# Modulated attention, recurrent coupling, routed experts, second attention and slot routing

A Trainium2 kernel in Tile, and a series of changes to it. Each change is traced through the code, then its result is given.

The activations stay in `X`, a `[128, 4096]` SBUF tile holding 32 sequences of 128 tokens, worked in eight chunks of 512 columns. The first phase runs 16 half-chunks `h` of four units `b`. `Staggered(0, 3, 4, 5)` issues `scores`, `turned`, `values` and `projected` of different units in one step, and from `h == 6` on a `twisted` cycle is woven into most half-chunks. TensorE writes eight PSUM banks handed out in the order `AABBBCCC`, ScalarE evaluates the functions in program order through `act`, and VectorE and GpSimd do the elementwise work. Tile orders each reader after its writer and gives a pool slot to a new tile only when the old tile's accesses are done. A second phase runs experts, a second attention and slot routing with two more pools.

## The inputs

The reference program's inputs, by name, type and shape:

~~~text
x: float32 [32, 128, 128]
cond_1024: float32 [32, 128]
L0_cond_weight: float32 [128, 128]
L0_attn_W_qkv: float32 [128, 3072]
L0_attn_W_out: float32 [1024, 128]
L0_cond2_W_f: float32 [128, 128]
L0_cond2_b_f: float32 [128]
L0_cond2_W_i: float32 [128, 128]
L0_cond2_b_i: float32 [128]
L0_cond2_W_h: float32 [128, 128]
L0_cond2_b_h: float32 [128]
L0_ffn_cn_w1: float32 [128, 128]
L0_ffn_cn_b1: float32 [128]
L0_ffn_cn_w2: float32 [128, 64]
L0_ffn_cn_b2: float32 [64]
L0_ffn_cn_w3: float32 [64, 32]
L0_ffn_cn_b3: float32 [32]
L0_ffn_cn_w4: float32 [32, 1]
L0_ffn_cn_b4: float32 [1]
L0_ffn_gc_w1: float32 [128, 64]
L0_ffn_gc_b1: float32 [64]
L0_ffn_gc_w2: float32 [64, 32]
L0_ffn_gc_b2: float32 [32]
L0_ffn_gc_w3: float32 [32, 1]
L0_ffn_gc_b3: float32 [1]
L0_ffn_adaptive_range: float32 [1]
L1_cond_gate_w: float32 [384, 4]
L1_cond_gate_b: float32 [4]
L1_cond_time_w: float32 [128, 8]
L1_cond_time_b: float32 [8]
L1_cond_ew1: float32 [4, 128, 512]
L1_cond_eb1: float32 [4, 512]
L1_cond_ew2: float32 [4, 512, 128]
L1_cond_eb2: float32 [4, 128]
L1_cond_sw1: float32 [128, 512]
L1_cond_sb1: float32 [512]
L1_cond_sw2: float32 [512, 128]
L1_cond_sb2: float32 [128]
L1_attn_Wq: float32 [128, 128]
L1_attn_bq: float32 [128]
L1_attn_Wk: float32 [128, 128]
L1_attn_bk: float32 [128]
L1_attn_Wv: float32 [128, 128]
L1_attn_bv: float32 [128]
L1_attn_gamma: float32 [128]
L1_attn_beta: float32 [128]
L1_cond2_base_layer: float32 [128, 128]
L1_cond2_w1: float32 [128, 128]
L1_cond2_b1: float32 [128]
L1_cond2_w2: float32 [128, 2048]
L1_cond2_b2: float32 [2048]
L1_cond2_ln_g: float32 [128]
L1_cond2_ln_b: float32 [128]
L1_ffn_slot_init: float32 [64, 128]
L1_ffn_w1: float32 [256, 64]
L1_ffn_b1: float32 [64]
L1_ffn_w2: float32 [64, 64]
L1_ffn_b2: float32 [64]
L1_ffn_tau: float32 [1]
L1_ffn_Wih: float32 [384, 128]
L1_ffn_Whh: float32 [384, 128]
L1_ffn_bih: float32 [384]
L1_ffn_bhh: float32 [384]
L1_ffn_wq: float32 [128, 32]
L1_ffn_bq: float32 [32]
L1_ffn_wk: float32 [128, 32]
L1_ffn_bk: float32 [32]
L1_ffn_wv: float32 [128, 128]
L1_ffn_bv: float32 [128]
L1_ffn_ln_g: float32 [128]
L1_ffn_ln_b: float32 [128]
L1_ffn_wvp: float32 [128, 128]
L1_ffn_bvp: float32 [128]
L1_ffn_wo: float32 [128, 128]
L1_ffn_bo: float32 [128]
~~~

## The kernel

This version passes the check below. Parts that the changes do not touch are left out, as marked.

~~~python
import math
from contextlib import ExitStack
import numpy as np
import concourse.bacc as bacc
import concourse.bass as bass
import concourse.tile as tile
from concourse import mybir
from concourse.bass_utils import run_bass_kernel_spmd
F32 = mybir.dt.float32
BF16 = mybir.dt.bfloat16
U32 = mybir.dt.uint32
I32 = mybir.dt.int32
AF = mybir.ActivationFunctionType
ALU = mybir.AluOpType
AX = mybir.AxisListType
P = 128
B = 32
S = 128
D = 128
NT = B * S
CB = 4
CH = CB * S
NCH = NT // CH
NEG = -1e30
IMM = -3.0e38
LH = S // 3
def _rows(a):
    a = np.asarray(a)
    out = np.zeros((P, a.shape[1]), np.float32)
    out[: a.shape[0]] = a
    return out
def _col(v):
    v = np.asarray(v)
    return v.reshape(v.shape[0], 1)
def _rep(v, n=P):
    v = np.asarray(v).reshape(1, -1)
    return np.broadcast_to(v, (n, v.shape[1]))
def _const_causal():
    q, k = np.arange(P)[:, None], np.arange(P)[None, :]
    return np.where(k <= q, 0.0, NEG).astype(np.float32)
def _const_twist():
    t = np.zeros((P, P), np.float32)
    for j in range(P):
        t[(j + 64) % P, j] = 1.0 if j < 32 or j >= 96 else -1.0
    return t
def _const_headmask():
    p, j = np.arange(P)[:, None] % 32 // 8, np.arange(4)[None, :]
    return np.where(p == j, 1.0 / math.sqrt(8.0), 0.0).astype(np.float32)
def _const_rankmask():
    p, j = np.arange(P)[:, None] // 8 % 4, np.arange(4)[None, :]
    return (p == j).astype(np.float32)
def _const_reset():
    r = np.ones((P, CH), np.float32)
    r[:, ::S] = 0.0
    return r
def _const_before():
    e, j = np.arange(4)[:, None], np.arange(4)[None, :]
    return np.broadcast_to((j < e).astype(np.float32).reshape(1, 16), (2 * CB, 16))
EW = 512 + 512 + 4 + 1 + S
# ... lines 60 to 72 left out
def _packs(i):
# ... lines 74 to 78 left out
    base = [
        ("ident", np.eye(P, dtype=np.float32)),
        ("causal", _const_causal()),
        ("cond_w", g("L0_cond_weight")),
        ("condT", cond.T),
# ... lines 84 to 92 left out
        ("cn_b2", _col(np.tile(n0("cn_b2"), 2))),
        ("cn_b3", _col(np.tile(n0("cn_b3"), 2))),
# ... lines 95 to 109 left out
        ("f_b1", _col(np.tile(f("b1"), 2))),
# ... lines 111 to 127 left out
    mix = [
# ... lines 129 to 134 left out
        ("cn_w3", np.tile(n0("cn_w3"), (2, 1))),
        ("cn_w4", np.tile(np.broadcast_to(n0("cn_w4"), (32, P)), (2, 1))),
# ... lines 137 to 163 left out
    ffn = [
        ("f_w1a", f("w1")[:D]),
        ("f_w1b", np.tile(f("w1")[D:], (1, 2))),
        ("f_w2", np.tile(f("w2"), (2, 1))),
# ... lines 168 to 181 left out
class Staggered:
    def __init__(self, *lags):
        self.lags, self.items, self.t = lags, [], 0
    def push(self, *stages):
        self.items.append(stages)
        self._step()
    def comes(self, *stages):
        self.items.append(stages)
    def stages(self, *ks):
        self._stages(ks)
    def newest(self):
        self._stages(range(1))
        self.t += 1
    def _stages(self, ks):
        for k in ks:
            n = self.t - self.lags[k]
            if 0 <= n < len(self.items) and k < len(self.items[n]) and self.items[n][k]:
                self.items[n][k]()
    def _step(self):
        self._stages(range(len(self.lags)))
        self.t += 1
    def flush(self):
        for _ in range(max(self.lags)):
            self._step()
def program(ctx, tc, out, xT, packs, where):
    nc = tc.nc
    pinned = []
    class Pinned:
        def __init__(self, engine, pinned):
            self.engine, self.pinned = engine, pinned
        def __getattr__(self, name):
            f = getattr(self.engine, name)
            def call(*args, **kwargs):
                ins = f(*args, **kwargs)
                return tc.keep_in_program_order(ins) if self.pinned else ins
            return call
    pinned_g = []
    V, T, G, A = Pinned(nc.vector, pinned), Pinned(nc.tensor, pinned), Pinned(nc.gpsimd, pinned_g), nc.scalar
    wpool = ctx.enter_context(tc.tile_pool(name="weights", bufs=1))
    psum = ctx.enter_context(tc.tile_pool(name="psum", bufs=1, space=bass.MemoryType.PSUM))
    small = ctx.enter_context(tc.tile_pool(name="small", bufs=1))
    loaded = {}
    def load(name, pool, eng):
        ap = packs[name]
        t = pool.tile([P, ap.shape[1]], F32, tag="w_" + name, name="w_" + name, bufs=1)
        n = ap.shape[1]
        step = 2048
        for c0 in range(0, n, step):
            c1 = min(n, c0 + step)
            eng.dma_start(t[:, c0:c1], ap[:, c0:c1])
        loaded[name] = t
    def w(name):
        pack, rows, c0, n = where[name]
        return loaded[pack][:rows, c0 : c0 + n]
    RING = "AABBBCCC"
    turn = {"all": 0, "scores": 0}
    short = []
    def bank(tag):
        return psum.tile([P, 512], F32, tag="ps" + tag, name="ps", bufs=RING.count(tag))
    def ps():
        if short:
            return bank("C")
        turn["all"] += 1
        return bank(RING[(turn["all"] - 1) % 8])
    def ps_scores():
        turn["scores"] += 1
        return bank(RING[(turn["scores"] - 1) % 5])
    def mm(out_, lhsT, rhs, start=True, stop=True):
        T.matmul(out_, lhsT=lhsT, rhs=rhs, start=start, stop=stop)
    def inner(ap, n):
        return ap.unsqueeze(2).to_broadcast([ap.shape[0], ap.shape[1], n])
    def outer(ap, n):
        return ap.unsqueeze(1).to_broadcast([ap.shape[0], n, ap.shape[1]])
    def tt(eng, out_, a, b, op):
        eng.tensor_tensor(out_, a, b, op)
    X = wpool.tile([P, NT], F32, tag="X", name="X")
    load("base", wpool, nc.sync)
    for g in range(NCH):
        (nc.sync if g % 2 else nc.scalar).dma_start(X[:, bass.ts(g, CH)], xT[:, bass.ts(g, CH)])
    def col(g):
        return X[:, bass.ts(g, CH)]
    def b3(ap):
        return ap.rearrange("p (b s) -> p b s", s=S)
    def halves(ap):
        return ap.rearrange("p (u t) -> p u t", u=2)
    ident = w("ident")
    ones = w("ones")
    causal = w("causal")
    condT = w("condT")
    def stile(shape, name):
        return small.tile(shape, F32, tag=name, name=name)
    def rstd_of(var, shape, name, eps):
        t = stile(shape, name)
        V.tensor_scalar(t, var, eps, None, ALU.add)
        A.activation(t, t, AF.Sqrt)
        V.reciprocal(t, t)
        return t
# ... lines 279 to 298 left out
    def act(*args, **kwargs):
        return tc.keep_in_program_order(A.activation(*args, **kwargs))
    silu_c = stile([P, B], "silu_c")
    mpool = ctx.enter_context(tc.tile_pool(name="mixs", bufs=2))
    left, right = ExitStack(), ExitStack()
    apool = left.enter_context(tc.tile_pool(name="a0", bufs=2))
    tpool = ctx.enter_context(tc.tile_pool(name="t2", bufs=2, side="right"))
    qpool = right.enter_context(tc.tile_pool(name="a0q", bufs=2, side="right"))
    load("attn0", qpool, nc.gpsimd)
    load("attn0o", apool, nc.gpsimd)
    load("mix", wpool, nc.sync)
    load("moe", wpool, nc.sync)
    load("attn1", wpool, nc.sync)
    load("ffn", wpool, nc.sync)
    load("lowr", qpool, nc.sync)
    w_qkv, w_out = w("w_qkv"), w("w_out")
    twice16 = wpool.tile([P, 2, P], BF16, tag="twice16", name="twice16")
    for u in range(2):
        V.tensor_copy(halves(twice16[:, u, :]), outer(ident[:, bass.ts(u, 64)], 2))
    bars16 = wpool.tile([P, P], BF16, tag="bars16", name="bars16")
    V.tensor_scalar(bars16, ident, NEG, None, ALU.mult)
    causal16 = qpool.tile([P, 2, 64], BF16, tag="causal16", name="causal16", bufs=1)
    V.tensor_copy(causal16, outer(causal[:, 0:64], 2))
    zeros = wpool.tile([P, S], F32, tag="zeros", name="zeros")
    G.memset(zeros, 0.0)
    def const(name, src, scale):
        t = stile([P, 1], name)
        V.tensor_scalar(t, src, scale, None, ALU.mult)
        return t
    hb3 = const("hb3", w("gc_b3"), 0.5)
    hb4 = const("hb4", w("cn_b4"), 0.5)
    ar7 = const("ar7", w("arange"), 0.7)
    ar3 = const("ar3", w("arange"), 0.3)
    hTs, qks, vs, oTs = {}, {}, {}, {}
    on_vector = []
    def modulated(g):
        bs = slice(g * CB, (g + 1) * CB)
        xs = qpool.tile([P, CH], F32, tag="xs", name="xs", bufs=1)
        tt(G, b3(xs), b3(col(g)), inner(ysT[:, bs], S), ALU.mult)
        p = ps()
        mm(p, w("cond_w"), xs)
        hTs[g] = qpool.tile([P, CH], F32, tag="hT", name="hT")
        tt(V, b3(hTs[g]), b3(p), inner(dT[:, bs], S), ALU.mult)
    def projections(h):
        g, u = h // 2, h % 2
        qks[h], vs[h] = {}, {}
        def qk(i):
            c0 = (4 * u + i // 2) * P + (i % 2) * 1024
            p = ps()
            mm(p, w_qkv[:, c0 : c0 + P], hTs[g])
            t = qpool.tile([P, CH], F32, tag="qk", name="qk", bufs=16)
            act(t, p, AF.Copy, scale=1.0 if i % 2 else 0.125)
            qks[h][i] = t
        def vv(b):
            c0 = 2048 + u * 512
            p = ps()
            mm(p, hTs[g][:, bass.ts(b, S)], w_qkv[:, c0 : c0 + 512])
            t = apool.tile([P, 8, 64], F32, tag="v", name="v", bufs=8)
            act(t, p.rearrange("p (h d) -> p h d", d=64), AF.Copy)
            o = apool.tile([P, 4, 64], F32, tag="vo", name="vo", bufs=8)
            nc.sync.dma_start(o[64:P], t[0:64, 4:8])
            vs[h][b] = t, o
        return [lambda i=i: qk(i) for i in range(8)] + [lambda b=b: vv(b) for b in range(4)]
    def unit(h, b):
        g = h // 2
        cs = bass.ts(b, S)
        q2 = slice(b * S, b * S + 64), slice(b * S + 64, b * S + S)
        at = {}
        if b == 0:
            oTs[h] = apool.tile([P, 4, CH], F32, tag="oT", name="oT")
        def scores():
            two = [ps()[:, 0 : 3 * S].rearrange("p (c k) -> p c k", k=192) for par in range(2)]
            for late in (1, 0):
                for slot in range(2):
                    for k in range(4):
                        par, side = k % 2, (k // 2 + k) % 2
                        r = slice(64 * par, 64 * par + 64)
                        i = 2 * slot + side
                        o = two[par][64 * side : 64 * side + 64, slot, slice(0, S) if late else slice(S, 192)]
                        mm(o, qks[h][2 * i][r, q2[late]], qks[h][2 * i + 1][r, cs if late else q2[0]], start=bool(late) and slot == 0, stop=False)
            for par in range(2):
                mm(two[par][:, :, 64:192], twice16[:, 0, :], outer(causal16.rearrange("p u k -> p (u k)"), 2), start=False)
            s = apool.tile([P, 6, S], F32, tag="s_sb", name="s_sb", bufs=5)
            m6 = apool.tile([P, 2, 2, 3], F32, tag="s_max6", name="s_max6", bufs=5)
            nm = apool.tile([P, 2, 2], F32, tag="s_max", name="s_max", bufs=5)
            for par in range(2):
                V.tensor_reduce(m6[:, par], two[par].rearrange("p c (n k) -> p c n k", k=64), AX.X, ALU.max, negate=True)
                tt(V, nm[:, par], m6[:, par, :, 0], m6[:, par, :, 1], ALU.min)
                tt(V, s[:, 4:6, bass.ts(par, 64)], two[par][:, :, S:192], inner(m6[:, par, :, 2], 64), ALU.add)
                for slot in range(2):
                    act(s[:, 2 * par + slot], two[par][:, slot, 0:S], AF.Exp, bias=nm[:, par, slot : slot + 1])
            act(s[:, 4:6], s[:, 4:6], AF.Exp)
            sm = apool.tile([P, 8], F32, tag="s_sum", name="s_sum", bufs=5)
            late, early = s[:, 0:4], s[:, 4:6].rearrange("p c (n k) -> p (c n) k", k=64)
            if h == 2 * NCH - 1 and b >= CB - 2:
                V.tensor_reduce(sm[:, 0:4], late, AX.X, ALU.add)
                V.tensor_reduce(sm[:, 4:8], early, AX.X, ALU.add)
                V.reciprocal(sm, sm)
                tt(V, late, late, inner(sm[:, 0:4], S), ALU.mult)
                tt(G, early, early, inner(sm[:, 4:8], 64), ALU.mult)
            else:
                half = apool.tile([P, 4, 64], F32, tag="s_half", name="s_half")
                tt(G, half, late[:, :, 0:64], late[:, :, 64:128], ALU.add)
                part = apool.tile([P, 8, 32], F32, tag="s_part", name="s_part")
                tt(G, part[:, 0:4], half[:, :, 0:32], half[:, :, 32:64], ALU.add)
                tt(G, part[:, 4:8], early[:, :, 0:32], early[:, :, 32:64], ALU.add)
                V.tensor_reduce(sm, part, AX.X, ALU.add)
                V.reciprocal(sm, sm)
                tt(G, late, late, inner(sm[:, 0:4], S), ALU.mult)
                tt(G, early, early, inner(sm[:, 4:8], 64), ALU.mult)
            at["s"] = s
        def turned():
            pT = apool.tile([P, 6, S], F32, tag="pT", name="pT", bufs=3)
            p = ps()
            for i in range(4):
                T.transpose(p[:, bass.ts(i, S)], at["s"][:, i, :], ident)
            if on_vector:
                V.tensor_copy(pT[:, 0:4], b3(p))
            else:
                act(pT[:, 0:4], b3(p), AF.Copy)
            p = ps()
            for i in range(2):
                T.transpose(p[:, bass.ts(i, S)], at["s"][:, 4 + i, :], ident)
            V.tensor_copy(pT[:, 4:6], b3(p)[:, 0:2])
            at["pT"] = pT
        def values():
            p = ps()
            (v, vo), pT = vs[h][b], at["pT"]
            for late in (1, 0):
                for i in range(4):
                    slot, side = i // 2, i % 2
                    for par in range(2):
                        o = p[64 * par : 64 * par + 64, i * S + 64 * late : i * S + 64 * late + 64]
                        r = slice(0, P) if late else slice(64 * par, 64 * par + 64)
                        vh = v[r, 4 * par + i, :] if late or not par else vo[r, i, :]
                        mm(o, vh, pT[r, 2 * par + slot if late else 4 + slot, bass.ts(side, 64)])
            V.tensor_copy(oTs[h][:, :, cs], b3(p))
        def projected():
            u = h % 2
            p = ps()
            for m in range(4):
                mm(p, w_out[:, bass.ts(4 * u + m, D)], oTs[h][:, m, :], start=(m == 0), stop=(m == 3))
            tt(V, col(g), col(g), p, ALU.add)
        return [scores, turned, values] + ([projected] if b == CB - 1 else [])
    Fs = {}
    def recurrence(g, three):
        bs = slice(g * CB, (g + 1) * CB)
        F = mpool.tile([P, CH], F32, tag="F", name="F", bufs=3)
        I, C, R = three
# ... lines 448 to 467 left out
        for b in range(CB):
            cs = bass.ts(b, S)
            V.tensor_tensor_scan(C[:, cs], F[:, cs], zeros, condT[:, g * CB + b : g * CB + b + 1], ALU.mult, ALU.add)
            V.tensor_tensor_scan(
                b3(R)[:, b, ::-1], b3(F)[:, b, ::-1], zeros, 1.0, ALU.mult, ALU.add
            )
        tt(G, I, I, R, ALU.mult)
# ... lines 475 to 478 left out
    def twisted(g0, cyc, turned):
# ... lines 480 to 483 left out
        def first():
            at["h1"] = []
            for g in gs:
                p = ps()
                mm(p, w("cn_w1"), Fs[g])
                h1 = mpool.tile([P, CH], F32, tag="h1", name="h1")
                act(h1, p, AF.Gelu, bias=w("cn_b1"))
                at["h1"].append(h1)
            if cyc == 0:
                gct = mpool.tile([P, nb], F32, tag="gct", name="gct")
                for k, g in enumerate(gs):
                    V.tensor_reduce(gct[:, k * CB : (k + 1) * CB], b3(Fs[g]), AX.X, ALU.add)
                V.tensor_scalar(gct, gct, 1.0 / S, None, ALU.mult)
                p = ps()
                mm(p[:64, :nb], w("gc_w1"), gct)
                at["g1"] = mpool.tile([64, nb], F32, tag="g1", name="g1")
                act(at["g1"], p[:64, :nb], AF.Gelu, bias=w("gc_b1"))
        def second():
            p = ps()
            for k in range(2):
                mm(p[64 * k : 64 * k + 64], w("cn_w2"), at["h1"][k])
            at["h2"] = mpool.tile([P, CH], F32, tag="h2", name="h2", bufs=1)
            act(at["h2"], p, AF.Gelu, bias=w("cn_b2"))
            if cyc == 0:
                p = ps()
                mm(p[:32, :nb], w("gc_w2"), at["g1"])
                at["g2"] = mpool.tile([32, nb], F32, tag="g2", name="g2")
                act(at["g2"], p[:32, :nb], AF.Gelu, bias=w("gc_b2"))
        def third():
# ... lines 513 to 516 left out
            at["h3"] = mpool.tile([64, CH], F32, tag="h3", name="h3", bufs=1)
            act(at["h3"], p[:64], AF.Gelu, bias=w("cn_b3"))
            if cyc == 0:
                p = ps()
                mm(p[:, :nb], w("gc_w3"), at["g2"])
                tg = mpool.tile([P, nb], F32, tag="tg", name="tg")
                act(tg, p[:, :nb], AF.Tanh, bias=hb3, scale=0.5)
                cBs[g0] = mpool.tile([P, nb], F32, tag="cB", name="cB")
                V.tensor_scalar(cBs[g0], tg, ar7, 0.1, ALU.mult, ALU.add)
        def fourth():
            two = [ps(), ps()]
            for k in range(2):
                r = slice(32 * k, 32 * k + 32)
                mm(two[k], w("cn_w4")[r], at["h3"][r])
            at["th"] = []
            for k, g in enumerate(gs):
                th = mpool.tile([P, CH], F32, tag="th", name="th")
                act(th, two[k], AF.Tanh, bias=hb4, scale=0.5)
                at["th"].append(th)
            at["TF"] = turned
            if cyc == 0:
# ... lines 538 to 540 left out
        def coupled():
            for k, g in enumerate(gs):
                th = at["th"][k]
                cB = cBs[g0][:, k * CB : (k + 1) * CB]
                V.scalar_tensor_tensor(b3(th), b3(th), ar3, inner(cB, S), ALU.mult, ALU.add)
                F, TF = Fs[g], at["TF"][k]
                if cyc < 2:
                    v = mpool.tile([P, CH], F32, tag="h1", name="v")
                    tt(G if short else V, v, th, F, ALU.mult)
                tt(V, th, th, TF, ALU.mult)
                tt(G if k else V, F, F, th, ALU.add)
                if cyc < 2:
                    tt(V if cyc == 0 else G, turned[k], TF, v, ALU.subtract)
                if cyc == 2:
                    tt(G, col(g), col(g), Fs[g], ALU.add)
        return [first, second, third, fourth, coupled]
    picks = {}
    table = packs["expert"].rearrange("p (e c) -> (p e) c", e=4)
    def routed(g0):
        nb = 2 * CB
        bs = slice(g0 * CB, g0 * CB + nb)
        def rt(shape, name, dt=F32):
            return mpool.tile(shape, dt, tag="r_" + name, name="r_" + name, bufs=1)
        if not short:
            yield
            yield
        seg = rt([P, 3, nb], "seg")
        x3 = X[:, g0 * CH : (g0 + 2) * CH].rearrange("p (b s) -> p b s", s=S)
        for k, (s0, s1) in enumerate(((0, LH), (LH, 2 * LH), (2 * LH, S))):
            V.tensor_reduce(seg[:, k, :], x3[:, :, s0:s1], AX.X, ALU.add)
        agg = rt([P, 3, nb], "agg")
        tt(V, agg[:, 1, :], seg[:, 0, :], seg[:, 2, :], ALU.add)
# ... lines 573 to 597 left out
        eq = rt([nb, 4, 4], "eq")
        tt(V, gt, outer(gl, 4), inner(gl, 4), ALU.is_gt)
        tt(V, eq, outer(gl, 4), inner(gl, 4), ALU.is_equal)
        tt(V, eq, eq, w("before").rearrange("p (e j) -> p e j", j=4), ALU.mult)
        tt(V, gt, gt, eq, ALU.add)
# ... lines 603 to 613 left out
        hotx = rt([nb, 2, 4], "hotx")
        tt(V, hotx, hot, outer(w("experts"), 2), ALU.mult)
        V.tensor_reduce(pick[:, 0:2], hotx, AX.X, ALU.add)
        tt(V, hotx, hot, outer(gl, 2), ALU.mult)
        V.tensor_reduce(pick[:, 2:4], hotx, AX.X, ALU.add)
        wd = rt([nb, 4, nb], "wd")
        tt(V, wd, inner(pick, nb), outer(ident[:nb, :nb], 4), ALU.mult)
        yield
        yield
        p = ps()
        mm(p[:, : 4 * nb], ones[:nb, :], wd.rearrange("p e b -> p (e b)"))
        rows = small.tile([P, 2, nb], U32, tag=f"rows{g0}", name="rows")
# ... lines 626 to 629 left out
    def prepared():
        p = ps()
        mm(p[:, :B], w("a_w1"), aeT)
        ah = stile([P, B], "ah")
        act(ah, p[:, :B], AF.Gelu, bias=w("a_b1"))
        p = ps()
        for k in range(16):
            mm(p[:, bass.ts(k, B)], w("a_w2")[:, bass.ts(k, P)], ah)
        xab = mpool.tile([P, CH], F32, tag="h1", name="xab").rearrange("p (k b r) -> p k b r", k=2, r=8)
        for k in range(2):
            tt(
                V,
                xab[:, k].rearrange("p b r -> p r b"),
                p[:, bass.ts(k, 256)].rearrange("p (r b) -> p r b", b=B),
                inner(w("a_b2")[:, 8 * k : 8 * k + 8], B),
                ALU.add,
            )
        p = ps()
        for i in range(2):
            for k in range(2):
                T.transpose(
                    p[:, bass.ts(2 * i + k, P)], xab[:, i, 16 * k : 16 * k + 16, :].rearrange("p b r -> p (b r)"), ident
                )
        V.tensor_copy(xabT, p.rearrange("p (i k d) -> p i k d", k=2, d=P))
        smean = stile([P, 1], "smean")
        V.tensor_reduce(smean, w("f_slotT"), AX.X, ALU.add)
        V.tensor_scalar(smean, smean, 1.0 / NS, None, ALU.mult)
        p = ps()
        mm(p[:, 0:1], w("f_w1b"), smean)
        tt(V, cb1, p[:, 0:1], w("f_b1"), ALU.add)
        V.tensor_scalar(itau, w("f_tau"), -1.0, None, ALU.mult)
        tt(V, itau, itau, w("f_tau"), ALU.max)
        V.tensor_scalar(itau, itau, 0.1, None, ALU.add)
        V.reciprocal(itau, itau)
        V.tensor_scalar(b2t, w("f_b2"), itau, None, ALU.mult)
        tt(V, bg, w("f_bih"), w("f_bhh"), ALU.add)
        p = ps()
        for k in range(3):
            mm(p[:, bass.ts(k, NS)], w("f_whh")[:, bass.ts(k, P)], w("f_slotT"))
        for k in range(2):
            V.tensor_scalar(gh[:, k], p[:, bass.ts(k, NS)], bg[:, k : k + 1], None, ALU.add)
        V.tensor_scalar(ghn, p[:, 2 * NS : 3 * NS], w("f_bhh")[:, 2:3], 0.5, ALU.add, ALU.mult)
        p = ps()
        mm(p[:, :P], w("f_wvpT"), w("f_wo"))
        V.tensor_copy(wvo, p[:, :P])
        bx = stile([P, P], "cw2")
        V.tensor_scalar(bx, ones, w("f_bvp"), None, ALU.mult)
        p = ps()
        mm(p[:, :P], bx, w("f_wo"))
        tt(V, bvo, p[:, :P], w("f_bo"), ALU.add)
    NS = 64
# ... lines 681 to 690 left out
    NH = 2 * NCH
    modulated(0)
    for piece in projections(0):
        piece()
    pipe = Staggered(0, 3, 4, 5)
    turned = {}
    running = []
    for h in range(NH):
        pieces = projections(h + 1) if h + 1 < NH else []
        for b in range(CB):
            k = h - 6
            cycle = b == 2 and 0 <= k < NH - 7 and k % 4 < 3
            work = []
            if cycle:
                if k % 4 == 0:
                    turned = [tpool.tile([P, CH], F32, tag="t2", name="tw") for _ in range(2)]
                work = twisted(2 * (k // 4), k % 4, turned)
                work[0]()
                pipe.comes(*unit(h, b))
                on_vector.append(True)
                pipe.stages(1)
                on_vector.pop()
            else:
                pipe.push(*unit(h, b))
            for gen in list(running):
                if next(gen, gen) is gen:
                    running.remove(gen)
            if b == 1 and h >= 3 and h % 2 == 1:
                gen = recurrence((h - 3) // 2, [apool.tile([P, CH], F32, tag="rec%d" % i, name="rec", bufs=1) for i in range(3)])
                next(gen)
                running.append(gen)
            if b == 0 and h % 2 == 0 and h + 2 < NH:
                modulated(h // 2 + 1)
            if h == NH - 1 and b == 2:
                pinned_g.append(True)
            if b == 3 and k >= 0 and k % 4 == 2:
                running.append(routed(2 * (k // 4)))
            for i in range(3):
                if pieces:
                    pieces[3 * b + i]()
                if work:
                    if i == 0:
                        pipe.stages(2, 3)
                    work[i + 1]()
            if work:
                pinned.append(True)
                pipe.newest()
                work[4]()
                pinned.pop()
                if h == NH - 2:
                    prepared()
    right.close()
    xpool = ctx.enter_context(tc.tile_pool(name="l1x", bufs=1, side="right", reuse_waits="tile"))
    pool = None
    hmask = w("hmask")
    V1 = []
    def rest_opened():
        nonlocal pool
        left.close()
        pool = ctx.enter_context(tc.tile_pool(name="l1", bufs=1, reuse_waits="tile"))
        for i in range(2):
            v = pool.tile([P, 2 * CB, 8, 32], F32, tag=f"v{i}", name="v1")
            G.memset(v[:, :, :, 8:32], 0.0)
            G.memset(v[:, :, :, 8:9], 1.0)
            V1.append((v, pool.tile([P, CB, 8, 32], F32, tag=f"vo{i}", name="v1o")))
    XMs, Rs, MVs, prep = {}, {}, {}, {}
    known = set()
    short.append(True)
    def experts(g):
        xm = XMs[g] = xpool.tile([P, CH], F32, tag="xm", name="xm", bufs=3)
        rows, wB = picks[g - g % 2]
        at = {}
        def fetch(i):
            b, r = i // 2, i % 2
            k = g % 2 * CB + b
            ew = at["ew", i] = xpool.tile([P, EW], F32, tag="ew", name="ew", bufs=5)
            G.indirect_dma_start(ew, None, table, bass.IndirectOffsetOnAxis(ap=rows[:, r, k : k + 1], axis=0))
        def shared_in(k):
            p = bank("B")
            mm(p, w("sw1")[:, bass.ts(k, P)], col(g))
            hid = at["hid", k] = xpool.tile([P, CH], F32, tag="he", name="hid", bufs=5)
            act(hid, p, AF.Gelu_apprx_tanh, bias=w("sb1")[:, k : k + 1])
        def shared_out(k):
            hid = at["hid", k]
            if k == 0:
                at["p"] = bank("A")
            mm(at["p"], w("sw2")[:, bass.ts(k, D)], hid, start=(k == 0), stop=(k == 3))
            if k == 3:
                act(xm, at["p"], AF.Identity, bias=w("sb2"))
        def chosen_in(i):
            if ("ew", i) not in at:
                fetch(i)
            ew = at["ew", i]
            p = bank("B")
            for j in range(4):
                mm(p[:, bass.ts(j, S)], ew[:, bass.ts(j, P)], col(g)[:, bass.ts(i // 2, S)])
            he = at["he", i] = xpool.tile([P, 4, S], F32, tag="he", name="he", bufs=5)
            for j in range(4):
                act(he[:, j, :], p[:, bass.ts(j, S)], AF.Gelu_apprx_tanh, bias=ew[:, 1024 + j : 1025 + j])
        def chosen_out(i):
            b, r = i // 2, i % 2
            k = g % 2 * CB + b
            cs = bass.ts(b, S)
            if i % 4 == 0:
                at["y"] = bank("A")
# ... lines 796 to 799 left out
            t = xpool.tile([P, S], F32, tag="ye", name="ye", bufs=3)
            V.scalar_tensor_tensor(t, y, ew[:, 1028:1029], ew[:, 1029:EW], ALU.add, ALU.mult)
            V.scalar_tensor_tensor(xm[:, cs], t, wB[:, r, k : k + 1], xm[:, cs], ALU.mult, ALU.add)
        ins = [lambda k=k: shared_in(k) for k in range(4)] + [lambda i=i: chosen_in(i) for i in range(8)]
        outs = [lambda k=k: shared_out(k) for k in range(4)] + [lambda i=i: chosen_out(i) for i in range(8)]
        return ins, outs, [lambda i=i: fetch(i) for i in range(8)]
    def attention_inputs(g):
        xm = XMs[g]
        vf = mpool.tile([P, CB, D], F32, tag="h3", name="vf", bufs=1)
        qm = pool.tile([P, CB], F32, tag="qm", name="qm", bufs=2)
        for k in range(2):
            p = ps()
            p3 = p[:, : 2 * (D + 1)].rearrange("p (b d) -> p b d", d=D + 1)
            for e in range(2):
                mm(p3[:, e], xm[:, bass.ts(2 * k + e, S)], w("wv"))
            tt(V, vf[:, 2 * k : 2 * k + 2], p3[:, :, 0:D], outer(w("bv"), 2), ALU.add)
            V.tensor_scalar(qm[:, 2 * k : 2 * k + 2], p3[:, :, D], 0.0, None, ALU.not_equal)
        mask16 = pool.tile([P, CB, S], BF16, tag="mask16", name="mask16", bufs=2)
# ... lines 818 to 820 left out
        qT = pool.tile([P, CH], F32, tag="qT", name="qT", bufs=2)
        pk = ps()
        mm(pk, w("wk"), xm)
        kT = pool.tile([P, CH], F32, tag="kT", name="kT", bufs=2)
# ... lines 825 to 827 left out
        MVs[g] = pool.tile([P, CB, 2], F32, tag="mv", name="mv", bufs=2)
# ... lines 829 to 831 left out
        for b in range(CB):
            mm(p[:, bass.ts(b, S)], mask16[:, b, :], bars16)
        tt(V, mask16, b3(p), outer(causal, CB), ALU.add)
        yield
        p = ps()
        for b in range(CB):
            T.transpose(p[:, bass.ts(b, S)], xm[:, bass.ts(b, S)], ident)
        R = Rs[g] = pool.tile([P, CB, D], F32, tag="R", name="R", bufs=2)
        act(R, b3(p), AF.Copy)
        yield
        v, vo = V1[g % 2]
# ... lines 843 to 845 left out
    def attention(g, b):
        cs = bass.ts(b, S)
        q2 = slice(b * S, b * S + 64), slice(b * S + 64, b * S + S)
        qT, kT, mask16, qm = prep[g]
        at = {}
        def masks(hg):
            if hg == 0:
                at["km"] = pool.tile([P, 4, S], F32, tag="km", name="km")
                tt(G, at["km"], outer(kT[:, cs], 4), inner(hmask, S), ALU.mult)
                at["p"] = []
            p = ps_scores()
            mm(p[:, 0 : 2 * S], twice16[:, 1, :], outer(mask16[:, b], 2), stop=False)
            mm(p[:, 2 * S : 3 * S], twice16[:, 0, :], outer(mask16[:, b, 0:64], 2), start=False, stop=False)
            at["p"].append(p)
        def scores():
            for late in (1, 0):
                for hg in range(4):
                    r = slice(32 * hg, 32 * hg + 32)
                    for side in range(2):
                        p = at["p"][hg][64 * side : 64 * side + 64, 0 : 2 * S] if late else at["p"][hg][64 * side : 64 * side + 64, 2 * S : 3 * S]
                        keys = at["km"][r, 2 * side : 2 * side + 2, : S if late else 64]
                        mm(p, qT[r, q2[late]], keys, start=False, stop=not late)
        def highest(hg):
            if hg == 0:
                at["m6"] = pool.tile([P, 4, 6], F32, tag="s1m6", name="s1m6", bufs=2)
                at["nm"] = pool.tile([P, 4, 2], F32, tag="s1max", name="s1max", bufs=2)
            p = at["p"][hg][:, 0 : 3 * S].rearrange("p (c k) -> p c k", k=64)
            V.tensor_reduce(at["m6"][:, hg, :], p, AX.X, ALU.max, negate=True)
            if hg % 2:
                c = slice(hg - 1, hg + 1)
                tt(V, at["nm"][:, c], at["m6"][:, c, 0:4:2], at["m6"][:, c, 1:4:2], ALU.min)
        def weights(hg):
            if hg == 0:
                at["s"] = pool.tile([P, 12, S], F32, tag="s1", name="s1", bufs=2)
            for u in range(2):
                act(at["s"][:, 2 * hg + u, :], at["p"][hg][:, bass.ts(u, S)], AF.Exp, bias=at["nm"][:, hg, u : u + 1])
        def early(hg):
            p = at["p"][hg][:, 2 * S : 3 * S]
            tt(V, halves(at["s"][:, 8 + hg, :]), halves(p), inner(at["m6"][:, hg, 4:6], 64), ALU.add)
        def early_weights():
            if "e" not in at:
                act(at["s"][:, 8:12], at["s"][:, 8:12], AF.Exp)
            at["e"] = True
        def turned(c):
            p = at["t", c] = ps()
            for j in range(4):
                T.transpose(p[:, bass.ts(j, S)], at["s"][:, 4 * c + j, :], ident)
        def kept(c):
            if "pT" not in at:
                at["pT"] = pool.tile([P, 12, S], F32, tag="p1T", name="p1T", bufs=2)
            p = at["t", c]
            act(at["pT"][:, bass.ts(c, 4)], b3(p), AF.Copy)
        def values():
            p = at["v"] = ps()
            (v, vo), pT = V1[g % 2], at["pT"]
            for late in (1, 0):
                for hg in range(4):
                    for j in range(4):
                        side, u = j // 2, j % 2
                        o = p[32 * j : 32 * j + 32, hg * S + 64 * late : hg * S + 64 * late + 64]
                        r = slice(0, P) if late else slice(64 * u, 64 * u + 64)
                        k = 2 * hg + u if late else 8 + hg
                        vh = v[r, 2 * b + u, 2 * hg + side, :] if late or not u else vo[r, b, 2 * hg + side, :]
                        mm(o, vh, pT[r, k, 64 * side : 64 * side + 64])
        def valued():
            oS = mpool.tile([P, 4, S], F32, tag="th", name="oS")
            act(oS, b3(at["v"]), AF.Copy)
            at["o"] = oS
        def back():
            p = at["n"] = ps()
            for hg in range(4):
                T.transpose(p[:, bass.ts(hg, P)], at["o"][:, hg, :], ident)
        def sums():
            r = at["r"] = pool.tile([P, 16], F32, tag="rsum1", name="rsum1", bufs=2)
            V.reciprocal(r, at["n"].rearrange("p (h d) -> p h d", d=32)[:, :, 8])
        def normed():
            po = at["n"].rearrange("p (h d) -> p h d", d=32)
            o = pool.tile([P, 16, 8], F32, tag="o1", name="o1", bufs=2)
            V.scalar_tensor_tensor(o, po[:, :, 0:8], qm[:, b : b + 1], inner(at["r"], 8), ALU.mult, ALU.mult)
            Rb = Rs[g][:, b, :]
            tt(G, Rb, Rb, o.rearrange("p h d -> p (h d)"), ALU.add)
# ... lines 927 to 931 left out
    def moments(g, b):
        if (g, b) not in known:
            st = pool.tile([P, 6], F32, tag="st", name="st", bufs=2)
            V.bn_stats(st, Rs[g][:, b, :])
            V.bn_aggr(MVs[g][:, b, :], st)
        known.add((g, b))
    def root_of(var, name, eps):
        shape = [P, var.shape[1]]
        v, y, t = (pool.tile(shape, F32, tag=name + k, name=name, bufs=2) for k in "vyt")
        V.tensor_scalar(v, var, eps, None, ALU.add)
        V.tensor_scalar(t.bitcast(I32), v.bitcast(I32), 1, None, ALU.arith_shift_right)
        V.tensor_scalar(y.bitcast(I32), t.bitcast(I32), -1.0, float(0x5F3759DF), ALU.mult, ALU.add)
        for _ in range(3):
            tt(V, t, y, y, ALU.mult)
            V.scalar_tensor_tensor(t, t, -0.5, v, ALU.mult, ALU.mult)
            V.scalar_tensor_tensor(y, t, 1.5, y, ALU.add, ALU.mult)
        return y
    XCs, XNs, HSs, ALs, SIs, RZs, SNs, TKs, Ys, ATs = ({} for _ in range(10))
    W4 = CB * NS
    def s4(ap):
        return ap.rearrange("p (b s) -> p b s", s=NS)
    LWs = {}
    def layer_made(r):
        k, e = r // 2, slice(64 * (r % 2), 64 * (r % 2) + 64)
        rb = mpool.tile([P, CB, S], F32, tag="h3", name="rb", bufs=1)
        tt(G, rb[e], outer(xabT[e, 1, k, :], CB), inner(w("umask")[e], S), ALU.mult)
        yield
        two = [ps(), ps()]
        for i in range(2):
            e = slice(64 * (r % 2) + 32 * i, 64 * (r % 2) + 32 * i + 32)
            mm(two[i], xabT[e, 0, k, :], rb[e].rearrange("p b s -> p (b s)"))
        for i in range(2):
            lw = LWs[2 * r + i] = mpool.tile([P, CB, D], F32, tag="h1", name="lw")
            tt(V, lw, b3(two[i]), outer(w("a_base"), CB), ALU.add)
    def after_attention(g, alone=False):
        R, mv = Rs[g], MVs[g]
# ... lines 968 to 970 left out
        nm = pool.tile([P, CB], F32, tag="nmr", name="nmr", bufs=2)
# ... lines 972 to 984 left out
        xc = XCs[g] = mpool.tile([P, CH], F32, tag="F", name="xc", bufs=3)
# ... lines 986 to 994 left out
        xn = XNs[g] = pool.tile([P, CB, D + 1], F32, tag="xn", name="xn", bufs=2)
        G.memset(xn[:, :, D : D + 1], 1.0)
        p = ps()
        for b in range(CB):
            T.transpose(p[:, bass.ts(b, S)], xc[:, bass.ts(b, S)], ident)
        act(xn[:, :, 0:D], b3(p), AF.Copy)
    def hidden_alone(g):
        p = HSs[g, 0]
        HSs[g, 0] = mpool.tile([P, CH], F32, tag="h2", name="hs", bufs=1)
        act(HSs[g, 0][:NS], p[:NS], AF.Gelu, bias=cb1[:NS])
    def hidden(r):
        p = HSs[r]
        HSs[r] = mpool.tile([P, CH], F32, tag="h2", name="hs", bufs=1)
        act(HSs[r], p, AF.Gelu, bias=cb1)
    def routes_top(g):
# ... lines 1010 to 1015 left out
        two = tpool.tile([P, CH], F32, tag="t2", name="lg").rearrange("p (k b s) -> p k b s", k=2, s=NS)
# ... lines 1017 to 1019 left out
        m8 = pool.tile([P, CB, 8], F32, tag="m8", name="m8", bufs=2)
# ... lines 1021 to 1026 left out
    def routes_exp(*gs):
        for g in gs:
            lg, mr = ALs[g]
            act(lg, lg, AF.Exp)
    def routes(g):
        lg, mr = ALs[g]
        tt(V, lg, lg, mr, ALU.mult)
        sm = pool.tile([P, CB], F32, tag="smr", name="smr")
        V.tensor_reduce(sm, lg, AX.X, ALU.add)
        V.reciprocal(sm, sm)
        al = pool.tile([P, CB, NS], F32, tag="al", name="al", bufs=2)
# ... lines 1038 to 1046 left out
        rd = pool.tile([P, 2], F32, tag="rd", name="rd")
        V.tensor_scalar(rd, p3[:, :, D], 1e-8, None, ALU.add)
        V.reciprocal(rd, rd)
        si = pool.tile([P, 2, D], F32, tag="si", name="si")
# ... lines 1051 to 1054 left out
        alT = ATs[g] = pool.tile([P, 2, S], F32, tag="alT", name="alT", bufs=2)
# ... lines 1056 to 1060 left out
        siT = SIs[g] = pool.tile([P, W4], F32, tag="siT", name="siT", bufs=2)
        act(siT, p[:, :W4], AF.Copy)
    def slots_new(g):
# ... lines 1064 to 1068 left out
        rz = pool.tile([P, 2, W4], F32, tag="rz", name="rz", bufs=2)
# ... lines 1070 to 1078 left out
        n = pool.tile([P, W4], F32, tag="n", name="n", bufs=2)
# ... lines 1080 to 1084 left out
        sn = SNs[g] = pool.tile([P, W4], F32, tag="sn", name="sn", bufs=2)
# ... lines 1086 to 1089 left out
        for k, (wt, bt) in enumerate((("f_wq", "f_bq"), ("f_wk", "f_bk"))):
            mm(p[:32, bass.ts(k, W4)], w(wt), sn)
            t = pool.tile([32, W4], F32, tag=wt, name="slot_qk")
# ... lines 1093 to 1097 left out
        sv = pool.tile([64, CB, D], F32, tag="svs", name="svs", bufs=2)
# ... lines 1099 to 1107 left out
        m = pool.tile([P, 2], F32, tag="sl_max", name="sl_max", bufs=2)
        V.tensor_reduce(m, p3, AX.X, ALU.max)
        s = pool.tile([P, 2, NS], F32, tag="sl_s", name="sl_s", bufs=2)
        tt(V, s, p3, inner(m, NS), ALU.subtract)
        TKs[g] = s, m, sv
    def slots_exp(*gs):
        for g in gs:
            act(TKs[g][0], TKs[g][0], AF.Exp, scale=float(32 ** -0.5))
    def slots_told(g):
# ... lines 1117 to 1129 left out
        pT = pool.tile([64, 2, P], F32, tag="sl_pT", name="sl_pT")
        act(pT, p[:64, : 2 * P].rearrange("p (q s) -> p q s", s=P), AF.Copy)
        y = Ys[g] = pool.tile([P, 2, D], F32, tag="y", name="y", bufs=2)
        act(y, p[:, 2 * D :].rearrange("p (q d) -> p q d", d=D), AF.Copy)
        yield
        ot = mpool.tile([P, CB, D], F32, tag="h1", name="ot")
# ... lines 1136 to 1147 left out
        mv = pool.tile([P, 2, 2], F32, tag="ymv", name="ymv", bufs=2)
        for q in range(2):
            st = pool.tile([P, 6], F32, tag="st", name="st", bufs=2)
# ... lines 1151 to 1160 left out
        yT = pool.tile([P, 2 * P], F32, tag="yT", name="yT")
# ... lines 1162 to 1166 left out
        sv = pool.tile([P, 2, D], F32, tag="sv", name="sv")
# ... lines 1168 to 1179 left out
    def beta_added(g):
        G.tensor_scalar(col(g), col(g), w("beta"), None, ALU.add)
    TURN, NP = 24 + 2 * CB, NCH // 2
    END = TURN * NP
    plan = {}
    def at(i, f, *args):
        plan.setdefault(i, []).append((f, args))
    at(24, routed, NCH - 4)
    at(26, routed, NCH - 2)
    def first_pieces():
# ... lines 1190 to 1192 left out
        def tick():
            for gen in list(running):
                if next(gen, gen) is gen:
                    running.remove(gen)
        def several(*fs):
            for f in fs:
                f()
        def cycle(g0, cyc, turned, k, n):
            several(*ins[k : k + n])
            for i, f in enumerate(twisted(g0, cyc, turned)):
                several(f, *outs[k + i : min(k + i + 1, k + n)])
# ... lines 1204 to 1209 left out
        gen = recurrence(NCH - 1, [apool.tile([P, CH], F32, tag="rec%d" % i, name="rec", bufs=1) for i in range(3)])
# ... lines 1211 to 1216 left out
        last = [tpool.tile([P, CH], F32, tag="t2", name="tw") for _ in range(2)]
# ... lines 1218 to 1259 left out
        def do(it, name, *args):
            if it:
                it[name](*args)
# ... lines 1263 to 1301 left out
    def steps(i):
        for gen in list(running):
            if next(gen, gen) is gen:
                running.remove(gen)
        for f, args in plan.get(i, []):
            gen = f(*args)
            if gen is not None and next(gen, gen) is not gen:
                running.append(gen)
# ... lines 1310 to 1342 left out
def build(inputs):
# ... lines 1344 to 1355 left out
    args = {
        n: nc.dram_tensor(n, a.shape, mybir.dt.from_np(a.dtype), kind="ExternalInput").ap() for n, a in arrays.items()
    }
    out = nc.dram_tensor("out_x", (B, S, D), F32, kind="ExternalOutput").ap()
# ... lines 1360 to 1363 left out
def kernel(**inputs):
    nc, arrays = build(inputs)
    r = run_bass_kernel_spmd(nc, [arrays], core_ids=[0])
    return r.results[0]["out_x"]
~~~

## The check

Each version is built for the chip and then run in the instruction-level simulator with its race detector on. The run must end, and the outputs must be finite and agree with the reference within bounds. A version can fail by a data race (a PSUM bank conflict among them), a semaphore race, a deadlock, NaN or inf, wrong values, a read of memory that it has not written, or a refusal by the build. The simulator fills memory that was never written with NaN and refuses most reads of bytes that still belong to an earlier tile. Tile gives a tile its slot at its first write; tiles of one tag take their slots in the order in which the code first writes them, while other ready work may be reordered; a deadlock over slots is found when the kernel is built.

## Change 1, to the kernel above

~~~diff
--- before.py
+++ after.py
@@ -412,10 +412,7 @@
             p = ps()
             for i in range(4):
                 T.transpose(p[:, bass.ts(i, S)], at["s"][:, i, :], ident)
-            if on_vector:
-                V.tensor_copy(pT[:, 0:4], b3(p))
-            else:
-                act(pT[:, 0:4], b3(p), AF.Copy)
+            act(pT[:, 0:4], b3(p), AF.Copy)
             p = ps()
             for i in range(2):
                 T.transpose(p[:, bass.ts(i, S)], at["s"][:, 4 + i, :], ident)
~~~

The change removes the `on_vector` branch in `turned`, so the first four transposed blocks are always copied into `pT[:, 0:4]` by `act`. Two things are to be checked: whether that copy, held in ScalarE program order behind the Gelus of `first`, waits on nothing that a later `act` must produce, and whether both copies into `pT` are complete before `values` reads it.

On a cycle unit `work[0]()` issues the Gelus into `h1`, and `pipe.stages(1)` then runs `turned` for the unit three steps back. Each Gelu needs one of two `h1` slots. The holders before it are the `v` tiles, read inside the same `coupled`, or after `cyc == 2` the previous `h1` pair, read by that cycle's `second`. The copy needs four transposes of `at["s"]`, whose last writers stand in a `scores` call three steps earlier, and one of three `pT` slots. That slot belonged to the unit six steps back, which `values` read two steps ago. The transposes also wait for a `ps()` bank, and each earlier `ps()` tile in the printed code of this phase is read in the call that made it. Every wait of this `act` points to earlier code, so none points to a later `act`.

The copy fills blocks 0 to 3 and `V.tensor_copy` fills blocks 4 and 5, from two `ps()` tiles. `values` for this unit comes one step later: its late matmuls read block `2 * par + slot`, 0 to 3, and its early ones `4 + slot`. Both copies are traced before these reads of the same tile, so Tile makes TensorE wait for ScalarE and VectorE. `on_vector` is still filled and emptied, but nothing reads it.

Verdict: it passes the check.

Result: the version passed the check.

## Change 2, on top of change 1

~~~diff
--- before.py
+++ after.py
@@ -185,10 +185,9 @@
     def push(self, *stages):
         self.items.append(stages)
         self._step()
-    def comes(self, *stages):
+    def older(self, *stages):
         self.items.append(stages)
-    def stages(self, *ks):
-        self._stages(ks)
+        self._stages(range(1, len(self.lags)))
     def newest(self):
         self._stages(range(1))
         self.t += 1
@@ -317,8 +316,9 @@
         V.tensor_copy(halves(twice16[:, u, :]), outer(ident[:, bass.ts(u, 64)], 2))
     bars16 = wpool.tile([P, P], BF16, tag="bars16", name="bars16")
     V.tensor_scalar(bars16, ident, NEG, None, ALU.mult)
-    causal16 = qpool.tile([P, 2, 64], BF16, tag="causal16", name="causal16", bufs=1)
-    V.tensor_copy(causal16, outer(causal[:, 0:64], 2))
+    causal16 = qpool.tile([P, 3, 64], BF16, tag="causal16", name="causal16", bufs=1)
+    V.memset(causal16[:, 0], 0.0)
+    V.tensor_copy(causal16[:, 1:3], outer(causal[:, 0:64], 2))
     zeros = wpool.tile([P, S], F32, tag="zeros", name="zeros")
     G.memset(zeros, 0.0)
     def const(name, src, scale):
@@ -330,7 +330,6 @@
     ar7 = const("ar7", w("arange"), 0.7)
     ar3 = const("ar3", w("arange"), 0.3)
     hTs, qks, vs, oTs = {}, {}, {}, {}
-    on_vector = []
     def modulated(g):
         bs = slice(g * CB, (g + 1) * CB)
         xs = qpool.tile([P, CH], F32, tag="xs", name="xs", bufs=1)
@@ -375,9 +374,7 @@
                         r = slice(64 * par, 64 * par + 64)
                         i = 2 * slot + side
                         o = two[par][64 * side : 64 * side + 64, slot, slice(0, S) if late else slice(S, 192)]
-                        mm(o, qks[h][2 * i][r, q2[late]], qks[h][2 * i + 1][r, cs if late else q2[0]], start=bool(late) and slot == 0, stop=False)
-            for par in range(2):
-                mm(two[par][:, :, 64:192], twice16[:, 0, :], outer(causal16.rearrange("p u k -> p (u k)"), 2), start=False)
+                        mm(o, qks[h][2 * i][r, q2[late]], qks[h][2 * i + 1][r, cs if late else q2[0]], start=False, stop=not late and slot == 1)
             s = apool.tile([P, 6, S], F32, tag="s_sb", name="s_sb", bufs=5)
             m6 = apool.tile([P, 2, 2, 3], F32, tag="s_max6", name="s_max6", bufs=5)
             nm = apool.tile([P, 2, 2], F32, tag="s_max", name="s_max", bufs=5)
@@ -543,7 +540,7 @@
                 F, TF = Fs[g], at["TF"][k]
                 if cyc < 2:
                     v = mpool.tile([P, CH], F32, tag="h1", name="v")
-                    tt(G if short else V, v, th, F, ALU.mult)
+                    tt(G, v, th, F, ALU.mult)
                 tt(V, th, th, TF, ALU.mult)
                 tt(G if k else V, F, F, th, ALU.add)
                 if cyc < 2:
@@ -558,9 +555,6 @@
         bs = slice(g0 * CB, g0 * CB + nb)
         def rt(shape, name, dt=F32):
             return mpool.tile(shape, dt, tag="r_" + name, name="r_" + name, bufs=1)
-        if not short:
-            yield
-            yield
         seg = rt([P, 3, nb], "seg")
         x3 = X[:, g0 * CH : (g0 + 2) * CH].rearrange("p (b s) -> p b s", s=S)
         for k, (s0, s1) in enumerate(((0, LH), (LH, 2 * LH), (2 * LH, S))):
@@ -703,12 +697,7 @@
                     turned = [tpool.tile([P, CH], F32, tag="t2", name="tw") for _ in range(2)]
                 work = twisted(2 * (k // 4), k % 4, turned)
                 work[0]()
-                pipe.comes(*unit(h, b))
-                on_vector.append(True)
-                pipe.stages(1)
-                on_vector.pop()
-            else:
-                pipe.push(*unit(h, b))
+            (pipe.older if cycle else pipe.push)(*unit(h, b))
             for gen in list(running):
                 if next(gen, gen) is gen:
                     running.remove(gen)
@@ -720,22 +709,20 @@
                 modulated(h // 2 + 1)
             if h == NH - 1 and b == 2:
                 pinned_g.append(True)
+            if cycle and h == NH - 2:
+                prepared()
             if b == 3 and k >= 0 and k % 4 == 2:
                 running.append(routed(2 * (k // 4)))
             for i in range(3):
                 if pieces:
                     pieces[3 * b + i]()
                 if work:
-                    if i == 0:
-                        pipe.stages(2, 3)
                     work[i + 1]()
             if work:
                 pinned.append(True)
                 pipe.newest()
                 work[4]()
                 pinned.pop()
-                if h == NH - 2:
-                    prepared()
     right.close()
     xpool = ctx.enter_context(tc.tile_pool(name="l1x", bufs=1, side="right", reuse_waits="tile"))
     pool = None
~~~

The change widens `causal16`, edits the score and mask matmuls, runs older pipeline stages together through `older`, puts `v` on GpSimd, drops yields in `routed`, and calls `prepared` earlier. Two things are to be checked: whether each `two[par]` bank is opened by a `start=True` matmul and receives `causal16` before it is reduced, and whether `xab` can take its `h1` slot before `second` is issued.

Ahead of the first `scores`, `modulated(0)` makes one `ps()` call and `projections(0)` twelve, so these thirteen tiles have passed through eight banks, each written by `mm` with its default `start=True`. `two` takes the next two calls. All sixteen score matmuls now carry `start=False`, and the `causal16` matmul after them is gone. `causal16` is widened and filled, yet no matmul reads it. The Trainium skill's PSUM page says that a matmul with the first flag clears the written-bits, and that one without it adds where a bit is set. The earlier tile's bits are set, so the score matmuls add onto bytes that still belong to that tile, and `V.tensor_reduce` would take the sums.

`xab` needs one of two `h1` slots, held until the matmuls of `second` read them. Those read `at["h1"]` and `w("cn_w2")`, nothing that `prepared` writes, so no data holds them behind `xab`; the order of their `ps()` tiles turns on lines left out.

The missing mask would also let later keys into the softmax, but the stale read comes first, at `h == 0`. On a chip the scores would carry old projections too.

Verdict: it reads memory that it has not written, or goes out of bounds.

Result: the version read memory that it had not written, or went out of bounds.

~~~text
RuntimeError: Attempt to read data for psum tensor ps_220 (id: 16) accessed memory that's potentially conflicting with
  - ps_179 (line 239, 
~~~

## Change 3, to the kernel above

~~~diff
--- before.py
+++ after.py
@@ -375,9 +375,7 @@
                         r = slice(64 * par, 64 * par + 64)
                         i = 2 * slot + side
                         o = two[par][64 * side : 64 * side + 64, slot, slice(0, S) if late else slice(S, 192)]
-                        mm(o, qks[h][2 * i][r, q2[late]], qks[h][2 * i + 1][r, cs if late else q2[0]], start=bool(late) and slot == 0, stop=False)
-            for par in range(2):
-                mm(two[par][:, :, 64:192], twice16[:, 0, :], outer(causal16.rearrange("p u k -> p (u k)"), 2), start=False)
+                        mm(o, qks[h][2 * i][r, q2[late]], qks[h][2 * i + 1][r, cs if late else q2[0]], start=False, stop=not late and slot == 1)
             s = apool.tile([P, 6, S], F32, tag="s_sb", name="s_sb", bufs=5)
             m6 = apool.tile([P, 2, 2, 3], F32, tag="s_max6", name="s_max6", bufs=5)
             nm = apool.tile([P, 2, 2], F32, tag="s_max", name="s_max", bufs=5)
@@ -546,7 +544,7 @@
                 F, TF = Fs[g], at["TF"][k]
                 if cyc < 2:
                     v = mpool.tile([P, CH], F32, tag="h1", name="v")
-                    tt(G if short else V, v, th, F, ALU.mult)
+                    tt(G, v, th, F, ALU.mult)
                 tt(V, th, th, TF, ALU.mult)
                 tt(G if k else V, F, F, th, ALU.add)
                 if cyc < 2:
@@ -561,9 +559,6 @@
         bs = slice(g0 * CB, g0 * CB + nb)
         def rt(shape, name, dt=F32):
             return mpool.tile(shape, dt, tag="r_" + name, name="r_" + name, bufs=1)
-        if not short:
-            yield
-            yield
         seg = rt([P, 3, nb], "seg")
         x3 = X[:, g0 * CH : (g0 + 2) * CH].rearrange("p (b s) -> p b s", s=S)
         for k, (s0, s1) in enumerate(((0, LH), (LH, 2 * LH), (2 * LH, S))):
~~~

The change gives all score matmuls in `scores` `start=False`, removes the `causal16` matmul after them, puts `v` on GpSimd and drops two yields in `routed`. Two things are to be checked: whether each `two[par]` bank is opened by a `start=True` matmul and receives the causal mask before it is reduced, and whether `routed` reads `X` only after `coupled` has added `Fs[g]` to it.

In the first unit `pipe.push` runs `scores` at once. One `ps()` call in `modulated(0)` and twelve in `projections(0)` stand before it, against eight banks, and each of those tiles was written with `start=True`, which leaves its written-bits set. Each `two[par]` bank then gets eight score matmuls, all with `start=False`; no other matmul in `scores` writes it. By the PSUM page of the Trainium skill nothing clears the bits, so these matmuls accumulate: their first act on the bank is to take up values that still belong to an earlier tile. That read is refused. A chip would be harmed as well, since old projections would be summed into the scores.

The mask is a second fault: `causal16` is filled but never reaches a bank, so later keys would count. It would show only in the outputs, after the refused read.

`routed` is appended at `b == 3`, after that unit's loop over `running`, so its first `next` comes at the following unit. `coupled` with `cyc == 2` added `Fs[g]` to both chunks at `b == 2`. Tile therefore orders the reductions of `x3` after both adds, and this place holds.

Verdict: it reads memory that it has not written, or goes out of bounds.

Result: the version read memory that it had not written, or went out of bounds.

~~~text
RuntimeError: Attempt to read data for psum tensor ps_219 (id: 16) accessed memory that's potentially conflicting with
  - ps_178 (line 240, 
~~~
